# A change to a kernel

A Trainium2 kernel in Tile for eight cores. Each change is traced through the code before it is run; then its result is given, and at the end why.

## The inputs

From the reference program:

~~~python
kernel_name = 'mk_prb_d2_jaxref_r8_ee9512'
~~~

The reference program's inputs, by name, type and shape, before any split over the cores:

~~~text
L0_attn_x: bfloat16 [8, 512, 128]
L0_attn_kernel: bfloat16 [3, 16, 128, 64]
L0_attn_WO: bfloat16 [1, 1024, 128]
L0_ffn_W_r: bfloat16 [128, 128]
L0_ffn_W_k: bfloat16 [128, 128]
L0_ffn_W_v: bfloat16 [128, 128]
L0_ffn_mu_r: bfloat16 [128]
L0_ffn_mu_k: bfloat16 [128]
L1_attn_Wq: bfloat16 [256, 128]
L1_attn_Wk: bfloat16 [256, 128]
L1_attn_Wv: bfloat16 [128, 128]
L1_attn_Wo: bfloat16 [128, 128]
L1_attn_gamma: bfloat16 [16]
L1_attn_beta: bfloat16 [16]
L1_ffn_router_w: bfloat16 [8, 128]
L1_ffn_w1: bfloat16 [8, 128, 512]
L1_ffn_b1: bfloat16 [8, 512]
L1_ffn_w2: bfloat16 [8, 512, 128]
L1_ffn_b2: bfloat16 [8, 128]
~~~

## The kernel

This version passes the check below. Parts that the changes do not touch are left out, as marked.

~~~python
import concourse.bass as bass
import concourse.tile as tile
from concourse import mybir
from concourse.masks import make_identity
F32 = mybir.dt.float32
BF = mybir.dt.bfloat16
I32 = mybir.dt.int32
ALU = mybir.AluOpType
ACT = mybir.ActivationFunctionType
AX = mybir.AxisListType
ET = mybir.EngineType
S = 512
C = 128
H0 = 16
D0 = 64
E = 8
HID = 512
CAP = 129
ROUNDS = 7
# ... lines 20 to 23 left out
def kernel(tc, ins, outs):
    nc = tc.nc
    out = outs[0]
    x_in = ins["L0_attn_x"]
    V, A, T, G = nc.vector, nc.scalar, nc.tensor, nc.gpsimd
    with (
# ... lines 30 to 41 stand in the diff
            return ap.rearrange("p a b -> p (a b)")
        x_sb = cp.tile([128, 4, C], BF, name="x_sb")
        ker = ins["L0_attn_kernel"]
        wq = cp.tile([128, H0, D0], BF, name="wq")
        wk = cp.tile([128, H0, D0], BF, name="wk")
        wv = cp.tile([128, H0, D0], BF, name="wv")
# ... lines 48 to 51 left out
        nc.sync.dma_start(out=wk[:, 0:HG], in_=kv[1][:, 0:HG])
        nc.scalar.dma_start(out=wq[:, HG:], in_=kv[0][:, HG:])
        nc.sync.dma_start(out=wk[:, HG:], in_=kv[1][:, HG:])
        nc.sync.dma_start(out=wv[:, 0:8], in_=kv[2][:, 0:8])
        nc.sync.dma_start(out=wv[:, 8:16], in_=kv[2][:, 8:16])
        wsm = cp.tile([128, 3, C], BF, name="wsm")
# ... lines 58 to 67 stand in the diff
            nc.sync.dma_start(out=wo0[64 * hh:64 * hh + 64, :, :], in_=wo_v[hh])
        w1qk = cp.tile([128, 4, C], BF, name="w1qk")
        nc.sync.dma_start(out=w1qk[:, 0:2, :], in_=ins["L1_attn_Wq"].rearrange("(i p) c -> p i c", p=128))
        nc.sync.dma_start(out=w1qk[:, 2:4, :], in_=ins["L1_attn_Wk"].rearrange("(i p) c -> p i c", p=128))
        w1vo = cp.tile([128, 2, C], BF, name="w1vo")
        nc.sync.dma_start(out=w1vo[:, 0, :], in_=ins["L1_attn_Wv"][:, :])
        nc.sync.dma_start(out=w1vo[:, 1, :], in_=ins["L1_attn_Wo"][:, :])
        rw = cp.tile([E, C], BF, name="rw")
        nc.sync.dma_start(out=rw[:], in_=ins["L1_ffn_router_w"][:, :])
        w1 = cp.tile([128, E, HID], BF, name="w1")
        w1b = cp.tile([128, E, HID], BF, name="w1b")
        w1_v = ins["L1_ffn_w1"].rearrange("e d h -> d e h")
        nc.sync.dma_start(out=w1[:], in_=w1_v)
        nc.sync.dma_start(out=w1b[:], in_=w1_v[127:128].to_broadcast([128, E, HID]))
        w2 = cp.tile([128, E, 4, C], BF, name="w2")
        nc.sync.dma_start(out=w2[:], in_=ins["L1_ffn_w2"].rearrange("e (k p) d -> p e k d", p=128))
        b2p = cp.tile([128, C], BF, name="b2p")
        ms = tc.manual_schedule(engines={ET.PE, ET.Activation, ET.DVE, ET.Pool})
        ms.__enter__()
        ident = cp.tile([128, 128], BF, name="ident")
        make_identity(nc, ident[:])
        nhalf = cp.tile([128, 4], F32, name="nhalf")
        G.memset(nhalf[:], -0.5)
        onesf = cp.tile([128, 128], F32, name="onesf")
# ... lines 92 to 97 stand in the diff
        def sumsq(grp):
            hs = slice(0, HG) if grp == 0 else slice(HG, H0)
            n = (HG if grp == 0 else H0 - HG) * D0
            for i, w in enumerate([wq, wk]):
                junk = wp.tile([128, 1024], BF, name="junk", tag="junk")
                A.activation(out=junk[:, 0:n], in_=flat(w[:, hs]), func=ACT.Square, accum_out=ssq[:, grp, i:i + 1])
        def guard(grp):
            p = mm()
# ... lines 106 to 108 left out
        def both():
            V.tensor_tensor(out=safe[:, 2:3], in0=safe[:, 0:1], in1=safe[:, 1:2], op=ALU.mult)
        sumsq(0)
        def ln_stats(src, n):
            st = wp.tile([128, 4, 6], F32, name="st")
            mv = wp.tile([128, 4, 2], F32, name="mv")
# ... lines 115 to 118 left out
            ve = wp.tile([128, 4], F32, name="ve")
            V.tensor_scalar(out=ve[:, 0:n], in0=mv[:, 0:n, 1], scalar1=1e-5, scalar2=None, op0=ALU.add)
            rs = wp.tile([128, 4], F32, name="rs")
            G.tensor_tensor(out=rs[:, 0:n], in0=ve[:, 0:n], in1=nhalf[:, 0:n], op=ALU.pow)
            return mv, rs
        def ln_apply(src, n, mv, rs, xn):
            for t in range(n):
                V.tensor_scalar(out=xn[:, t, :], in0=src[t], scalar1=mv[:, t, 0:1], scalar2=rs[:, t:t + 1], op0=ALU.subtract, op1=ALU.mult)
        wqs = cp.tile([128, H0, D0], BF, name="wqs")
# ... lines 128 to 135 stand in the diff
        ln_apply(src0, 4, mv0, rs0, xn)
        sumsq(1)
        tp = mmb()
        for t in range(4):
            T.transpose(tp[:, 128 * t:128 * t + 128], xn[:, t, :], ident[:])
        V.tensor_copy(out=xnT[:, 2:2 + S], in_=tp[:])
        xcur = xnT[:, 2:2 + S]
        SC = 1.0 / (D0 * D0 * H0)
        v_sb = cp.tile([128, 4, H0, D0 + 1], BF, name="v_sb")
        G.memset(v_sb[:, :, :, D0:D0 + 1], 1.0)
# ... lines 146 to 169 stand in the diff
            scs[u] = []
            for c in range(2):
                sc = big()
                for w in range(2):
                    kt = 2 * c + w
                    for hh in range(2):
                        lo = 64 * hh
                        T.matmul(sc[:, hh, 256 * w:256 * w + 256], lhsT=kT[lo:lo + 64, j, 128 * kt:128 * kt + 128], rhs=qT[lo:lo + 64, j, 256 * half:256 * half + 256], start=True, stop=True)
                scs[u].append(sc)
        def expo(u):
            eT = wp.tile([128, 2, 2, 512], BF, name="eT", tag="eT", bufs=3)
            for c in range(2):
# ... lines 182 to 221 stand in the diff
        def fold_o():
            G.tensor_scalar(out=flat(wos[:]), in0=flat(wo0[:]), scalar1=safe[:, 2:3], scalar2=None, op0=ALU.mult)
        def pool_consts():
# ... lines 225 to 234 stand in the diff
            G.memset(v1[:, :, :, 8:9], 1.0)
            G.memset(b2p[:], 0.0)
            for e in range(E):
                nc.gpsimd.dma_start(out=b2p[16 * e:16 * e + 1, :], in_=ins["L1_ffn_b2"][e:e + 1, :])
# ... lines 239 to 254 stand in the diff
        om = cp.tile([128, 2], F32, name="om")
        mur, muk, gam, bet = (cols[:, i:i + 1] for i in range(4))
        def columns():
            for i in range(2):
                V.tensor_copy(out=grow[:, i], in_=rows[:, 2 * C + 16 * i:2 * C + 16 * i + 16].unsqueeze(1).to_broadcast([1, 8, 16]))
            p = mm()
            for i, r in enumerate([rows[:, 0:C], rows[:, C:2 * C], flat(grow[:, 0]), flat(grow[:, 1])]):
                T.matmul(p[:, i:i + 1], lhsT=r, rhs=ones1[:], start=True, stop=True)
            V.tensor_copy(out=cols[:], in_=p[:, 0:4])
            for o in range(2):
                V.tensor_scalar(out=gb[:, o, :], in0=cols[:, 2:4], scalar1=par[:, o:o + 1], scalar2=None, op0=ALU.mult)
            V.tensor_scalar(out=om[:], in0=cols[:, 0:2], scalar1=-1.0, scalar2=1.0, op0=ALU.mult, op1=ALU.add)
        wrT = cp.tile([128, 2, C], BF, name="wrT")
        wkT = cp.tile([128, 2, C], BF, name="wkT")
        wvT = cp.tile([128, C], BF, name="wvT")
        def ffn_weights():
            t_ = mmb()
            for i in range(3):
                T.transpose(t_[:, 128 * i:128 * i + 128], wsm[:, i, :], ident[:])
            for i, (mu, w) in enumerate([(mur, wrT), (muk, wkT)]):
                V.tensor_scalar(out=w[:, 0, :], in0=t_[:, 128 * i:128 * i + 128], scalar1=mu, scalar2=None, op0=ALU.mult)
                V.tensor_scalar(out=w[:, 1, :], in0=t_[:, 128 * i:128 * i + 128], scalar1=om[:, i:i + 1], scalar2=None, op0=ALU.mult)
            V.tensor_scalar(out=wvT[:], in0=t_[:, 256:384], scalar1=0.5, scalar2=None, op0=ALU.mult)
        th = cp.tile([128, 512], F32, name="th")
        kr = cp.tile([128, 512], BF, name="kr")
# ... lines 280 to 290 stand in the diff
            T.matmul(kp[:], lhsT=wkT[:, 1, :], rhs=xnT[:, 1:1 + S], start=False, stop=True)
            V.tensor_scalar(out=kr[:], in0=kp[:], scalar1=0.0, scalar2=None, op0=ALU.max)
            G.tensor_tensor(out=ka[:], in0=kr[:], in1=kr[:], op=ALU.mult)
        def ffn_v():
            vp = mm()
            for t in range(4):
                T.matmul(vp[:, 128 * t:128 * t + 128], lhsT=ka[:, 128 * t:128 * t + 128], rhs=wvT[:], start=True, stop=True)
            V.scalar_tensor_tensor(out=resid[:], in0=th[:], scalar=1.0, in1=vp[:], op0=ALU.add, op1=ALU.mult)
        w1qkT = cp.tile([128, 4 * C], BF, name="w1qkT")
        wvo = cp.tile([128, 264], BF, name="wvo")
        def l1_weights_a():
            p = mm()
            for i in range(4):
                T.matmul(p[:, 128 * i:128 * i + 128], lhsT=w1qk[:, i, :], rhs=cent[:], start=True, stop=True)
            V.tensor_copy(out=w1qkT[:], in_=p[:])
        def l1_weights_b():
            t_ = mmb()
            for i in range(2):
                T.transpose(t_[:, 128 * i:128 * i + 128], w1vo[:, i, :], ident[:])
            T.transpose(t_[:, 256:264], rw[:], ident[0:8, 0:8])
            V.tensor_copy(out=wvo[:], in_=t_[:, 0:264])
        flag = cp.tile([1, 1], I32, name="flag")
        def set_flag():
            V.tensor_scalar(out=flag[:], in0=safe[0:1, 2:3], scalar1=-1.0, scalar2=1.0, op0=ALU.mult, op1=ALU.add)
        def fallback(fv):
# ... lines 316 to 319 left out
            with tc.If(fv == 1, preferred_fallthrough_block=False):
                with tc.For_i(0, 8 * 128, 128) as woff, tc.For_i(0, S, 128) as toff:
# ... lines 322 to 337 left out
                    for hh in range(2):
# ... lines 339 to 352 left out
                        for kt in range(4):
                            T.matmul(a_[:, 0:65], lhsT=pT[:, 128 * kt:128 * kt + 128], rhs=vs[:, kt, 65 * hh:65 * hh + 65], start=(kt == 0), stop=(kt == 3))
                        rec = wp.tile([128, 1], F32, name="recs", bufs=1)
                        V.reciprocal(out=rec[:], in_=a_[:, 64:65])
                        V.tensor_scalar(out=aps_[:, lo_:lo_ + 64], in0=a_[:, 0:64], scalar1=rec[:], scalar2=None, op0=ALU.mult)
                    tp_ = mmb()
                    T.transpose(tp_[:, 0:128], aps_[:], ident[:])
                    aT = wp.tile([128, 128], BF, name="aT", bufs=1)
                    V.tensor_copy(out=aT[:], in_=tp_[:, 0:128])
                    p = mm()
                    T.matmul(p[:, 0:128], lhsT=aT[:], rhs=ws[:, 2, :], start=True, stop=True)
                    V.tensor_tensor(out=xrf[:, bass.ds(toff, 128)], in0=xrf[:, bass.ds(toff, 128)], in1=p[:, 0:128], op=ALU.add)
        x1 = cp.tile([128, 4, C], F32, name="x1")
        x2T = cp.tile([128, S], BF, name="x2T")
        x2o = cp.tile([128, S], BF, name="x2o")
        xn2 = cp.tile([128, 4, C], BF, name="xn2")
        pr = cp.tile([128, S], F32, name="pr")
        qn = cp.tile([128, 2, 2, S], BF, name="qn")
        kn = cp.tile([128, 2, S], BF, name="kn")
        yat = cp.tile([128, 4, 128], BF, name="yat")
        yT = cp.tile([128, S], BF, name="yT")
        hT = cp.tile([128, E, 4, S], BF, name="hT")
        lnst = {}
        def cs(h):
# ... lines 377 to 389 stand in the diff
        def l1_x2T(h):
            t_ = mmb()
            for t in range(2):
# ... lines 393 to 426 stand in the diff
            for t in range(2):
                T.matmul(p[:, t, :], lhsT=x2T[:, 256 * h + 128 * t:256 * h + 128 * t + 128], rhs=w1qkT[:], start=True, stop=True)
            sq = wp.tile([128, 2, 512], BF, name="sq", tag="sq")
            A.activation(out=sq[:], in_=p[:], func=ACT.Square, scale=0.25)
            qks[h] = (p, sq)
        def qk_stats(h):
            p, sq = qks[h]
            va = wp.tile([128, 64], F32, name="va")
            V.tensor_reduce(out=va[:], in_=sq[:].rearrange("p t (g f) -> p (t g) f", f=16), axis=AX.X, op=ALU.add)
            V.tensor_scalar(out=va[:], in0=va[:], scalar1=1e-5, scalar2=None, op0=ALU.add)
            yy = wp.tile([128, 64], F32, name="yy")
# ... lines 438 to 444 stand in the diff
                G.tensor_tensor(out=yy[:], in0=yy[:], in1=t1[:], op=ALU.mult)
            qks[h] = (p, yy)
        def qk_norm(h):
            p, yy = qks[h]
# ... lines 449 to 468 stand in the diff
                T.matmul(p[:, 128 * t:128 * t + 128], lhsT=x2T[:, 256 * h + 128 * t:256 * h + 128 * t + 128], rhs=wvo[:, 0:128], start=True, stop=True)
            V.tensor_copy(out=v1[:, 2 * h:2 * h + 2, :, 0:8], in_=p[:, 0:256].rearrange("p (t n d) -> p t n d", t=2, n=16))
        def expert(e, h):
            p = big()
            pv = p[:].rearrange("p a (b c) -> p (a b) c", b=2)
            for k in range(4):
                T.matmul(pv[:, k, :], lhsT=w1[:, e, 128 * k:128 * k + 128], rhs=x2o[:, cs(h)], start=True, stop=True)
            A.activation(out=hT[:, e, :, cs(h)], in_=pv, func=ACT.Gelu)
        sqs = {}
        def sqtile(h, hf, gp, kind):
            t0 = 2 * h
            if kind == "d":
                n, blocks = 256, [(0, t0, t0, 1), (128, t0 + 1, t0 + 1, 1)]
            elif kind == "l":
                n, blocks = 128, [(0, t0, t0 + 1, 1)]
            else:
                n, blocks = 256, [(0, kind, t0, 2)]
            p = big()
            for o in range(2):
                for col, st, q0, nq in blocks:
                    for w in range(2):
                        r0 = 32 * (2 * gp + w)
                        T.matmul(p[:, w, o * n + col:o * n + col + 128 * nq], lhsT=kn[r0:r0 + 32, hf, 128 * st:128 * st + 128], rhs=qn[r0:r0 + 32, hf, o, 128 * q0:128 * (q0 + nq)], start=True, stop=True)
            s_ = wp.tile([128, 2, 2, n], BF, name="s%s" % kind, tag="s%s" % kind)
            A.activation(out=s_[:].rearrange("p a b c -> p a (b c)"), in_=p[:, :, 0:2 * n], func=ACT.Square, scale=0.25)
            if kind == "d":
                sv = s_[:].rearrange("p a b (t c) -> p (a b t) c", c=128)
                G.affine_select(out=sv, in_=sv, pattern=[[0, 8], [1, 128]], compare_op=ALU.is_ge, fill=0.0, base=0, channel_multiplier=-1)
            sqs[h, hf, gp, kind] = s_
        def sqav(h, hf, gp, a):
            t0 = 2 * h
            d, l_ = sqs[h, hf, gp, "d"], sqs[h, hf, gp, "l"]
            for w in range(2):
                for o in range(2):
                    hd = 8 * hf + 2 * (2 * gp + w) + o
                    for t in range(2):
                        for st in range(t0 + t + 1):
                            if st < t0:
                                l = sqs[h, hf, gp, st][:, w, o, 128 * t:128 * t + 128]
                            elif st == t0 + t:
                                l = d[:, w, o, 128 * t:128 * t + 128]
                            else:
# ... lines 511 to 517 stand in the diff
            V.reciprocal(out=den[:], in_=den[:])
            V.tensor_tensor(out=yat[:, 2 * h:2 * h + 2].rearrange("p t (n d) -> p t n d", d=8), in0=a[:, :, :, 0:8], in1=den[:].unsqueeze(3).to_broadcast([128, 2, 16, 8]), op=ALU.mult)
            t_ = mmb()
            for t in range(2):
                T.transpose(t_[:, 128 * t:128 * t + 128], yat[:, 2 * h + t], ident[:])
            V.tensor_copy(out=yT[:, cs(h)], in_=t_[:, 0:256])
        lo = cp.tile([128, 1], F32, name="lo")
        thr = cp.tile([128, 1], F32, name="thr")
        cmpj = cp.tile([128, S], BF, name="cmpj")
        def search(r):
            if r == 0:
                V.memset(lo[:], 0.0)
                V.tensor_copy(out=thr[:], in_=jst[:, 0:1])
            cnt = wp.tile([128, 1], F32, name="cnt")
            V.tensor_scalar(out=cmpj[:], in0=pr[:], scalar1=thr[:], scalar2=0.0, op0=ALU.is_ge, op1=ALU.add, accum_out=cnt[:])
            ind = wp.tile([128, 1], BF, name="ind")
            V.tensor_scalar(out=ind[:], in0=cnt[:], scalar1=float(CAP) - 0.5, scalar2=None, op0=ALU.is_ge)
            n = mm()
            T.matmul(n[:, 0:1], lhsT=bdf, rhs=ind[:], start=True, stop=True)
            V.scalar_tensor_tensor(out=lo[:], in0=n[:, 0:1], scalar=float(17.0 ** -(r + 1)), in1=lo[:], op0=ALU.mult, op1=ALU.add)
            if r + 1 < ROUNDS:
                V.tensor_tensor(out=thr[:], in0=lo[:], in1=jst[:, r + 1:r + 2], op=ALU.add)
        gT = cp.tile([128, S], BF, name="gT")
        gt = cp.tile([128, 4, E], F32, name="gt")
        def gates():
            V.scalar_tensor_tensor(out=gT[:], in0=pr[:], scalar=lo[:], in1=pr[:], op0=ALU.is_ge, op1=ALU.mult)
            t_ = mmb()
            for t in range(4):
                T.transpose(t_[:, 128 * t:128 * t + 128], gT[:, 128 * t:128 * t + 128], ident[:])
            V.tensor_copy(out=gt[:], in_=t_[:].rearrange("p (t e j) -> p t e j", t=4, e=8)[:, :, :, 0])
        mine = cp.tile([128, 4, C], BF, name="mine")
        def attn_add(h):
            p = mm()
            for t in range(2):
                c0 = 256 * h + 128 * t
                T.matmul(p[:, 128 * t:128 * t + 128], lhsT=yT[:, c0:c0 + 128], rhs=wvo[:, 128:256], start=True, stop=False)
                T.matmul(p[:, 128 * t:128 * t + 128], lhsT=gT[:, c0:c0 + 128], rhs=b2p[:], start=False, stop=True)
            x1h = flat(x1[:, 2 * h:2 * h + 2])
            V.tensor_tensor(out=x1h, in0=p[:, 0:256], in1=x1h, op=ALU.add)
        def ypair(h, e0):
            p = big()
            for w in range(2):
                for t in range(2):
                    c0 = 256 * h + 128 * t
                    for k in range(4):
                        T.matmul(p[:, w, 128 * t:128 * t + 128], lhsT=hT[:, e0 + w, k, c0:c0 + 128], rhs=w2[:, e0 + w, k, :], start=(k == 0), stop=(k == 3))
            for w in range(2):
# ... lines 565 to 586 stand in the diff
            return lambda: projq(j)
# ... lines 588 to 696 stand in the diff
~~~

## The check

Each version is built for the chip and then run in the instruction-level simulator with its race detector on. The run must end, and the outputs must be finite and agree with the reference within bounds. A version can fail by a data race, a semaphore race, a deadlock, NaN or inf, wrong values, a read of memory that it has not written, or a refusal by the build. The simulator fills memory that was never written with NaN and refuses most reads of bytes that still belong to an earlier tile. Tile gives a tile its slot at its first write; tiles of one tag take their slots in the order in which the code first writes them, while other ready work may be reordered; a deadlock over slots is found when the kernel is built.

## Change 1, to the kernel above

~~~diff
--- before.py
+++ after.py
@@ -30,12 +30,12 @@
         tc.sbuf_pool(name="const", bufs=1) as cp,
         tc.sbuf_pool(name="work", bufs=2) as wp,
         tc.psum_pool(name="psA", bufs=3) as psA,
-        tc.psum_pool(name="psM", bufs=2) as psM,
+        tc.psum_pool(name="psM", bufs=1) as psM,
     ):
-        def mm():
-            return psM.tile([128, 512], F32, name="mm", tag="mm")
-        def mmb():
-            return psM.tile([128, 512], BF, name="mmb", tag="mm")
+        def mm(tag="y"):
+            return psM.tile([128, 512], F32, name="mm", tag=tag)
+        def mmb(tag="y"):
+            return psM.tile([128, 512], BF, name="mmb", tag=tag)
         def big():
             return psA.tile([128, 2, 512], F32, name="sc", tag="sc")
         def flat(ap):
@@ -58,10 +58,10 @@
         for i, n in enumerate(["L0_ffn_W_r", "L0_ffn_W_k", "L0_ffn_W_v"]):
             nc.sync.dma_start(out=wsm[:, i, :], in_=ins[n][:, :])
         rows = cp.tile([1, 2 * C + 32], BF, name="rows")
-        nc.sync.dma_start(out=rows[:, 0:C], in_=ins["L0_ffn_mu_r"][None, :])
-        nc.sync.dma_start(out=rows[:, C:2 * C], in_=ins["L0_ffn_mu_k"][None, :])
-        nc.sync.dma_start(out=rows[:, 2 * C:2 * C + 16], in_=ins["L1_attn_gamma"][None, :])
-        nc.sync.dma_start(out=rows[:, 2 * C + 16:2 * C + 32], in_=ins["L1_attn_beta"][None, :])
+        nc.gpsimd.dma_start(out=rows[:, 0:C], in_=ins["L0_ffn_mu_r"][None, :])
+        nc.gpsimd.dma_start(out=rows[:, C:2 * C], in_=ins["L0_ffn_mu_k"][None, :])
+        nc.gpsimd.dma_start(out=rows[:, 2 * C:2 * C + 16], in_=ins["L1_attn_gamma"][None, :])
+        nc.gpsimd.dma_start(out=rows[:, 2 * C + 16:2 * C + 32], in_=ins["L1_attn_beta"][None, :])
         wo0 = cp.tile([128, 8, C], BF, name="wo0")
         wo_v = ins["L0_attn_WO"][0].rearrange("(d j hh) m -> hh d j m", j=8, hh=2)
         for hh in range(2):
@@ -92,6 +92,21 @@
         G.memset(onesf[:], 1.0)
         xnT = cp.tile([128, S + 2], BF, name="xnT")
         G.memset(xnT[:, 0:2], 0.0)
+        ones1 = cp.tile([1, 1], BF, name="ones1")
+        identf = cp.tile([128, 128], F32, name="identf")
+        bd = cp.tile([128, 8, 16], BF, name="bd")
+        bdf = flat(bd[:])
+        cent = cp.tile([128, 128], BF, name="cent")
+        par = cp.tile([128, 2], F32, name="par")
+        wide = cp.tile([128, 8], F32, name="wide")
+        jst = cp.tile([128, ROUNDS], F32, name="jst")
+        jv = cp.tile([128, 1], F32, name="jv")
+        ii = cp.tile([128, 1], I32, name="ii")
+        m127 = cp.tile([128, 2], F32, name="m127")
+        G.memset(bd[:], 1.0)
+        G.affine_select(out=bd[:], in_=bd[:], pattern=[[-16, 8], [0, 16]], compare_op=ALU.is_ge, fill=0.0, base=0, channel_multiplier=1)
+        G.affine_select(out=bd[:], in_=bd[:], pattern=[[16, 8], [0, 16]], compare_op=ALU.is_ge, fill=0.0, base=15, channel_multiplier=-1)
+        G.iota(ii[:], pattern=[[0, 1]], base=0, channel_multiplier=1)
         ssq = cp.tile([128, 2, 2], F32, name="ssq")
         safe = cp.tile([128, 3], F32, name="safe")
         lim = -1.0 if FORCE_SAFE else 2.0 * GUARD * 65536.0 / 128.0
@@ -128,8 +143,19 @@
         def fold_q(grp, eng):
             hs = slice(0, HG) if grp == 0 else slice(HG, H0)
             eng.tensor_scalar(out=flat(wqs[:, hs]), in0=flat(wq[:, hs]), scalar1=safe[:, grp:grp + 1], scalar2=None, op0=ALU.mult)
+        def dve_consts():
+            V.scalar_tensor_tensor(out=cent[:], in0=bdf, scalar=-1.0 / 16, in1=ident[:], op0=ALU.mult, op1=ALU.add)
+            V.tensor_copy(out=wide[:], in_=bd[:, :, 0])
+            for o in range(2):
+                V.tensor_reduce(out=par[:, o:o + 1], in_=wide[:, o:8:2], axis=AX.X, op=ALU.add)
+            V.tensor_scalar(out=ii[:], in0=ii[:], scalar1=15, scalar2=None, op0=ALU.bitwise_and)
+            V.tensor_copy(out=jv[:], in_=ii[:])
+            V.tensor_scalar(out=jv[:], in0=jv[:], scalar1=1.0, scalar2=None, op0=ALU.add)
+            for r in range(ROUNDS):
+                V.tensor_scalar(out=jst[:, r:r + 1], in0=jv[:], scalar1=float(17.0 ** -(r + 1)), scalar2=None, op0=ALU.mult)
         src0 = [x_sb[:, t, :] for t in range(4)]
         mv0, rs0 = ln_stats(src0, 4)
+        dve_consts()
         guard(0)
         fold_q(0, V)
         xn = cp.tile([128, 4, C], BF, name="xn0")
@@ -146,24 +172,28 @@
         qT = cp.tile([128, 8, S], BF, name="qT")
         kT = cp.tile([128, 8, S], BF, name="kT")
         attnT = cp.tile([128, 8, S], BF, name="attnT")
+        pend = []
         def projq(j):
             p = mm()
             T.matmul(p[:], lhsT=flat(wqs[:, 2 * j:2 * j + 2, :]), rhs=xcur, start=True, stop=True)
-            V.tensor_copy(out=qT[:, j, :], in_=p[:])
+            pend.append(lambda: V.tensor_copy(out=qT[:, j, :], in_=p[:]))
         def projk(j):
             p = mm()
             T.matmul(p[:], lhsT=flat(wk[:, 2 * j:2 * j + 2, :]), rhs=xcur, start=True, stop=True)
-            (A.copy if j == 0 else V.tensor_copy)(out=kT[:, j, :], in_=p[:])
+            pend.append(lambda: (A.copy if j == 0 else V.tensor_copy)(out=kT[:, j, :], in_=p[:]))
+        def projv(kt):
+            p = mm()
+            T.matmul(p[:], lhsT=xnT[:, 2 + 128 * kt:2 + 128 * kt + 128], rhs=flat(wv[:, 8:16, :]), start=True, stop=True)
+            pend.append(lambda: V.tensor_copy(out=v_sb[:, kt, 8:16, 0:D0], in_=p[:].rearrange("p (a b) -> p a b", a=8)))
+        def copies():
+            while pend:
+                pend.pop(0)()
         def projv2(kt0, copy):
             p = big()
             for w in range(2):
                 T.matmul(p[:, w], lhsT=xnT[:, 2 + 128 * (kt0 + w):130 + 128 * (kt0 + w)], rhs=flat(wv[:, 0:8, :]), start=True, stop=True)
             copy(out=v_sb[:, kt0:kt0 + 2, 0:8, 0:D0], in_=p[:].rearrange("p t (a b) -> p t a b", a=8))
-        def projv(half, kt):
-            p = mm()
-            T.matmul(p[:], lhsT=xnT[:, 2 + 128 * kt:2 + 128 * kt + 128], rhs=flat(wv[:, 8 * half:8 * half + 8, :]), start=True, stop=True)
-            V.tensor_copy(out=v_sb[:, kt, 8 * half:8 * half + 8, 0:D0], in_=p[:].rearrange("p (a b) -> p a b", a=8))
-        units = [(j, h) for j in range(5) for h in range(2)] + [(j, 0) for j in range(5, 8)] + [(j, 1) for j in range(5, 8)]
+        units = [(j, h) for j in range(4) for h in range(2)] + [(j, 0) for j in range(4, 8)] + [(j, 1) for j in range(4, 8)]
         eTs, aps, scs = {}, {}, {}
         def score(u):
             j, half = units[u]
@@ -182,40 +212,35 @@
                 A.activation(out=eT[:, c], in_=scs[u][c][:], func=ACT.Exp, scale=SC)
             eTs[u] = eT
             del scs[u]
-        def av(u):
+        xt = {}
+        def av_pe(u):
             j, half = units[u]
             eT = eTs.pop(u)
-            a = mm()
+            a = mm("x")
+            xt[u] = a
             for hh in range(2):
                 for qt in range(2):
                     o = 65 * (2 * hh + qt)
                     for kt in range(4):
                         lo = 256 * (kt % 2) + 128 * qt
                         T.matmul(a[:, o:o + 65], lhsT=eT[:, kt // 2, hh, lo:lo + 128], rhs=v_sb[:, kt, 2 * j + hh, :], start=(kt == 0), stop=(kt == 3))
-            av4 = a[:, 0:260].rearrange("p (h q c) -> p h q c", h=2, q=2)
+        def av_norm(u):
+            av4 = xt[u][:, 0:260].rearrange("p (h q c) -> p h q c", h=2, q=2)
             rec = wp.tile([128, 2, 2], F32, name="rec", tag="rec")
             V.reciprocal(out=rec[:], in_=av4[:, :, :, D0])
             ap = wp.tile([128, 2, 2 * D0], BF, name="ap", tag="ap", bufs=3)
             V.tensor_tensor(out=ap[:].rearrange("p q (h d) -> p h q d", h=2), in0=av4[:, :, :, 0:D0], in1=rec[:].unsqueeze(3).to_broadcast([128, 2, 2, D0]), op=ALU.mult)
             aps[u] = ap
-        def tpo(u):
-            j, half = units[u]
+        tps = {}
+        def tp_pe(u, host=None):
             ap = aps.pop(u)
-            t_ = mmb()
+            t_ = xt[host][:, 384:512].bitcast(BF) if host is not None else mmb("y")[:, 0:256]
             for q in range(2):
                 T.transpose(t_[:, 128 * q:128 * q + 128], ap[:, q, :], ident[:])
-            V.tensor_copy(out=attnT[:, j, 256 * half:256 * half + 256], in_=t_[:, 0:256])
-        ones1 = cp.tile([1, 1], BF, name="ones1")
-        identf = cp.tile([128, 128], F32, name="identf")
-        bd = cp.tile([128, 8, 16], BF, name="bd")
-        bdf = flat(bd[:])
-        cent = cp.tile([128, 128], BF, name="cent")
-        par = cp.tile([128, 2], F32, name="par")
-        wide = cp.tile([128, 8], F32, name="wide")
-        jst = cp.tile([128, ROUNDS], F32, name="jst")
-        jv = cp.tile([128, 1], F32, name="jv")
-        ii = cp.tile([128, 1], I32, name="ii")
-        m127 = cp.tile([128, 2], F32, name="m127")
+            tps[u] = t_
+        def tp_copy(u):
+            j, half = units[u]
+            V.tensor_copy(out=attnT[:, j, 256 * half:256 * half + 256], in_=tps.pop(u))
         xr = cp.tile([128, 4, C], F32, name="xr")
         v1 = cp.tile([128, 4, 16, 9], BF, name="v1")
         wos = cp.tile([128, 8, C], BF, name="wos")
@@ -225,10 +250,6 @@
             G.memset(ones1[:], 1.0)
             G.tensor_copy(out=xr[:], in_=x_sb[:])
             make_identity(nc, identf[:])
-            G.memset(bd[:], 1.0)
-            G.affine_select(out=bd[:], in_=bd[:], pattern=[[-16, 8], [0, 16]], compare_op=ALU.is_ge, fill=0.0, base=0, channel_multiplier=1)
-            G.affine_select(out=bd[:], in_=bd[:], pattern=[[16, 8], [0, 16]], compare_op=ALU.is_ge, fill=0.0, base=15, channel_multiplier=-1)
-            G.iota(ii[:], pattern=[[0, 1]], base=0, channel_multiplier=1)
             G.memset(m127[:], 1.0)
             G.affine_select(out=m127[:, 0:1], in_=m127[:, 0:1], pattern=[[0, 1]], compare_op=ALU.is_ge, fill=0.0, base=126, channel_multiplier=-1)
             G.affine_select(out=m127[:, 1:2], in_=m127[:, 1:2], pattern=[[0, 1]], compare_op=ALU.is_ge, fill=0.0, base=-127, channel_multiplier=1)
@@ -239,16 +260,6 @@
             for e in range(E):
                 G.tensor_tensor(out=w1[:, e, :], in0=w1[:, e, :], in1=w1b[:, e, :], op=ALU.subtract)
             nc.gpsimd.dma_start(out=w1[127:128, :, :], in_=ins["L1_ffn_b1"][None, :, :])
-        def dve_consts():
-            V.scalar_tensor_tensor(out=cent[:], in0=bdf, scalar=-1.0 / 16, in1=ident[:], op0=ALU.mult, op1=ALU.add)
-            V.tensor_copy(out=wide[:], in_=bd[:, :, 0])
-            for o in range(2):
-                V.tensor_reduce(out=par[:, o:o + 1], in_=wide[:, o:8:2], axis=AX.X, op=ALU.add)
-            V.tensor_scalar(out=ii[:], in0=ii[:], scalar1=15, scalar2=None, op0=ALU.bitwise_and)
-            V.tensor_copy(out=jv[:], in_=ii[:])
-            V.tensor_scalar(out=jv[:], in0=jv[:], scalar1=1.0, scalar2=None, op0=ALU.add)
-            for r in range(ROUNDS):
-                V.tensor_scalar(out=jst[:, r:r + 1], in0=jv[:], scalar1=float(17.0 ** -(r + 1)), scalar2=None, op0=ALU.mult)
         cols = cp.tile([128, 4], F32, name="cols")
         grow = cp.tile([1, 2, 8, 16], BF, name="grow")
         gb = cp.tile([128, 2, 2], F32, name="gb")
@@ -280,11 +291,11 @@
         ka = cp.tile([128, 512], BF, name="ka")
         resid = cp.tile([128, 512], F32, name="resid")
         def ffn_r():
-            zp = mm()
+            zp = mm("y")
             for t in range(4):
                 T.matmul(zp[:, 128 * t:128 * t + 128], lhsT=xnT[:, 2 + 128 * t:130 + 128 * t], rhs=wrT[:, 0, :], start=True, stop=False)
                 T.matmul(zp[:, 128 * t:128 * t + 128], lhsT=xnT[:, 1 + 128 * t:129 + 128 * t], rhs=wrT[:, 1, :], start=False, stop=True)
-            A.activation(out=th[:], in_=zp[:], func=ACT.Tanh, scale=0.5)
+            pend.append(lambda: A.activation(out=th[:], in_=zp[:], func=ACT.Tanh, scale=0.5))
         def ffn_k():
             kp = mm()
             T.matmul(kp[:], lhsT=wkT[:, 0, :], rhs=xcur, start=True, stop=False)
@@ -377,13 +388,17 @@
             return slice(256 * h, 256 * h + 256)
         def base(h):
             G.tensor_tensor(out=flat(xr[:, 2 * h:2 * h + 2]), in0=resid[:, cs(h)], in1=flat(xr[:, 2 * h:2 * h + 2]), op=ALU.add)
-        def l1_wo(h):
-            op = mm()
+        wop = {}
+        def wo_mm(h, js):
+            if h not in wop:
+                wop[h] = [mm(g) for g in (("y",) if h == 0 else ("y",))][0]
+            op = wop[h]
             for t in range(2):
                 lo_ = 256 * h + 128 * t
-                for j in range(8):
+                for j in js:
                     T.matmul(op[:, 128 * t:128 * t + 128], lhsT=attnT[:, j, lo_:lo_ + 128], rhs=wos[:, j, :], start=(j == 0), stop=(j == 7))
-            V.tensor_tensor(out=flat(x1[:, 2 * h:2 * h + 2]), in0=flat(xr[:, 2 * h:2 * h + 2]), in1=op[:, 0:256], op=ALU.add)
+        def wo_add(h):
+            V.tensor_tensor(out=flat(x1[:, 2 * h:2 * h + 2]), in0=flat(xr[:, 2 * h:2 * h + 2]), in1=wop[h][:, 0:256], op=ALU.add)
             lnst[h] = ln_stats([x1[:, 2 * h + t, :] for t in range(2)], 2)
         def l1_norm(h):
             ln_apply([x1[:, 2 * h + t, :] for t in range(2)], 2, *lnst[h], xn2[:, 2 * h:2 * h + 2])
@@ -393,34 +408,37 @@
                 T.transpose(t_[:, 128 * t:128 * t + 128], xn2[:, 2 * h + t, :], ident[:])
             V.tensor_copy(out=x2T[:, cs(h)], in_=t_[:, 0:256])
             V.tensor_scalar(out=x2o[:, cs(h)], in0=t_[:, 0:256], scalar1=m127[:, 0:1], scalar2=m127[:, 1:2], op0=ALU.mult, op1=ALU.add)
-        lgs = {}
-        def l1_router(h):
+        lgs = []
+        def l1_router():
             lp = mm()
-            for t in range(2):
-                T.matmul(lp[:, 8 * t:8 * t + 8], lhsT=x2T[:, 256 * h + 128 * t:256 * h + 128 * t + 128], rhs=wvo[:, 256:264], start=True, stop=True)
-            lpv = lp[:, 0:16].rearrange("p (t e) -> p t e", t=2)
-            mx4 = wp.tile([128, 2], F32, name="mx4")
+            for t in range(4):
+                T.matmul(lp[:, 8 * t:8 * t + 8], lhsT=x2T[:, 128 * t:128 * t + 128], rhs=wvo[:, 256:264], start=True, stop=True)
+            lpv = lp[:, 0:32].rearrange("p (t e) -> p t e", t=4)
+            mx4 = wp.tile([128, 4], F32, name="mx4")
             V.tensor_reduce(out=mx4[:], in_=lpv, axis=AX.X, op=ALU.max)
-            lg = wp.tile([128, 2, E], F32, name="lg")
-            V.tensor_tensor(out=lg[:], in0=lpv, in1=mx4[:].unsqueeze(2).to_broadcast([128, 2, E]), op=ALU.subtract)
+            lg = wp.tile([128, 4, E], F32, name="lg")
+            V.tensor_tensor(out=lg[:], in0=lpv, in1=mx4[:].unsqueeze(2).to_broadcast([128, 4, E]), op=ALU.subtract)
             A.activation(out=lg[:], in_=lg[:], func=ACT.Tanh, scale=0.5)
-            lgs[h] = lg
-        def l1_router2(h):
-            lg = lgs[h]
-            rd = wp.tile([128, 2, E], F32, name="rd")
+            lgs.append(lg)
+        def l1_router2():
+            lg = lgs[0]
+            rd = wp.tile([128, 4, E], F32, name="rd")
             V.tensor_scalar(out=rd[:], in0=lg[:], scalar1=-1.0, scalar2=1.0, op0=ALU.mult, op1=ALU.add)
             V.reciprocal(out=rd[:], in_=rd[:])
             V.scalar_tensor_tensor(out=lg[:], in0=lg[:], scalar=1.0, in1=rd[:], op0=ALU.add, op1=ALU.mult)
-            sm = wp.tile([128, 2], F32, name="sm")
+            sm = wp.tile([128, 4], F32, name="sm")
             V.tensor_reduce(out=sm[:], in_=lg[:], axis=AX.X, op=ALU.add)
             V.reciprocal(out=sm[:], in_=sm[:])
-            prb = wp.tile([128, 2, E, 16], F32, name="prb")
-            for t in range(2):
-                V.tensor_scalar(out=prb[:, t], in0=lg[:, t].unsqueeze(2).to_broadcast([128, E, 16]), scalar1=sm[:, t:t + 1], scalar2=None, op0=ALU.mult)
-            pp = mm()
-            for t in range(2):
+            V.tensor_tensor(out=lg[:], in0=lg[:], in1=sm[:].unsqueeze(2).to_broadcast([128, 4, E]), op=ALU.mult)
+            prb = wp.tile([128, 4, E, 16], F32, name="prb")
+            V.tensor_copy(out=prb[:], in_=lg[:].unsqueeze(3).to_broadcast([128, 4, E, 16]))
+            lgs.append(prb)
+        def l1_router3():
+            prb = lgs[1]
+            pp = mm("x")
+            for t in range(4):
                 T.transpose(pp[:, 128 * t:128 * t + 128], flat(prb[:, t]), identf[:])
-            V.tensor_copy(out=pr[:, cs(h)], in_=pp[:, 0:256])
+            V.tensor_copy(out=pr[:], in_=pp[:])
         qks = {}
         def qk_proj(h):
             p = big()
@@ -438,7 +456,7 @@
             t1 = wp.tile([128, 64], F32, name="t1")
             V.tensor_scalar(out=t1[:].bitcast(I32), in0=va[:].bitcast(I32), scalar1=1, scalar2=None, op0=ALU.arith_shift_right)
             G.tensor_scalar(out=yy[:].bitcast(I32), in0=t1[:].bitcast(I32), scalar1=-1.0, scalar2=float(0x5F3759DF), op0=ALU.mult, op1=ALU.add)
-            for _ in range(3):
+            for _ in range(2):
                 G.tensor_tensor(out=t1[:], in0=yy[:], in1=yy[:], op=ALU.mult)
                 G.tensor_tensor(out=t1[:], in0=t1[:], in1=va[:], op=ALU.mult)
                 G.tensor_scalar(out=t1[:], in0=t1[:], scalar1=-0.5, scalar2=1.5, op0=ALU.mult, op1=ALU.add)
@@ -449,20 +467,19 @@
             qk = wp.tile([128, 2, 512], BF, name="qk", tag="qk")
             V.tensor_tensor(out=qk[:].rearrange("p t (g f) -> p (t g) f", f=16), in0=p[:].rearrange("p t (g f) -> p (t g) f", f=16), in1=yy[:].unsqueeze(2).to_broadcast([128, 64, 16]), op=ALU.mult)
             qks[h] = qk
-        def qk_out(h):
+        def qk_out(h, z):
             qk = qks[h]
-            for z in range(2):
-                t_ = mmb()
-                tv = t_[:].rearrange("p (i t c) -> p i t c", i=2, t=2)
-                for i in range(2):
-                    for t in range(2):
-                        T.transpose(tv[:, i, t, :], qk[:, t, 256 * z + 128 * i:256 * z + 128 * i + 128], ident[:])
-                tf = t_[:].rearrange("p (i c) -> p i c", i=2)
-                if z == 0:
-                    for o in range(2):
-                        V.tensor_scalar(out=qn[:, :, o, cs(h)], in0=tf, scalar1=gb[:, o, 0:1], scalar2=gb[:, o, 1:2], op0=ALU.mult, op1=ALU.add)
-                else:
-                    V.tensor_scalar(out=kn[:, :, cs(h)], in0=tf, scalar1=gam, scalar2=bet, op0=ALU.mult, op1=ALU.add)
+            t_ = mmb()
+            tv = t_[:].rearrange("p (i t c) -> p i t c", i=2, t=2)
+            for i in range(2):
+                for t in range(2):
+                    T.transpose(tv[:, i, t, :], qk[:, t, 256 * z + 128 * i:256 * z + 128 * i + 128], ident[:])
+            tf = t_[:].rearrange("p (i c) -> p i c", i=2)
+            if z == 0:
+                for o in range(2):
+                    V.tensor_scalar(out=qn[:, :, o, cs(h)], in0=tf, scalar1=gb[:, o, 0:1], scalar2=gb[:, o, 1:2], op0=ALU.mult, op1=ALU.add)
+            else:
+                V.tensor_scalar(out=kn[:, :, cs(h)], in0=tf, scalar1=gam, scalar2=bet, op0=ALU.mult, op1=ALU.add)
         def l1_v(h):
             p = mm()
             for t in range(2):
@@ -511,7 +528,7 @@
                                 l = l_[:, w, o, :]
                             T.matmul(a[:, t, hd, :], lhsT=l, rhs=v1[:, st, hd, :], start=(st == 0), stop=(st == t0 + t))
         def avtile():
-            return mm()[:, 0:288].rearrange("p (t n c) -> p t n c", t=2, n=16)
+            return mm("x")[:, 0:288].rearrange("p (t n c) -> p t n c", t=2, n=16)
         def l1_attn_out(h, a):
             den = wp.tile([128, 2, 16], F32, name="den")
             V.tensor_scalar(out=den[:], in0=a[:, :, :, 8], scalar1=1e-5, scalar2=None, op0=ALU.add)
@@ -565,22 +582,27 @@
                 for t in range(2):
                     dst = mine if e0 + w == E - 1 else x1
                     V.scalar_tensor_tensor(out=dst[:, 2 * h + t, :], in0=p[:, w, 128 * t:128 * t + 128], scalar=gt[:, 2 * h + t, e0 + w:e0 + w + 1], in1=x1[:, 2 * h + t, :], op0=ALU.mult, op1=ALU.add)
-        def gather(h, eng):
-            every = cp.tile([128, 8, 2 * C], BF, name="every%d" % h)
+        def gather(t0, n, eng):
+            every = cp.tile([128, 8, n * C], BF, name="every%d" % t0)
             with tc.collective(replica_groups=[list(range(8))], shared_outs=[every[:]], sems=1) as cc:
                 (recv,) = cc.sems
-                cc.remote_dma_broadcast_einops(every[:], flat(mine[:, 2 * h:2 * h + 2]), remote_sem=recv, repeat="R p f -> S p R f")
+                cc.remote_dma_broadcast_einops(every[:], flat(mine[:, t0:t0 + n]), remote_sem=recv, repeat="R p f -> S p R f")
                 cc.wait_inc(recv, 16, acquire=[every[:]])
             ov = out.rearrange("r (t p) c -> p r t c", p=128)
-            for r in range(8):
-                eng(r).dma_start(out=ov[:, r, 2 * h:2 * h + 2], in_=every[:, r, :].rearrange("p (t c) -> p t c", t=2))
+            for r in range(0, 8, 2):
+                for t in range(n):
+                    eng(r).dma_start(out=ov[:, r:r + 2, t0 + t], in_=every[:, r:r + 2, 128 * t:128 * t + 128])
         projq(0)
-        projk(0)
+        copies()
+        p = mm("x")
+        T.matmul(p[:], lhsT=flat(wk[:, 0:2, :]), rhs=xcur, start=True, stop=True)
+        A.copy(out=kT[:, 0, :], in_=p[:])
         projv2(0, A.copy)
         projv2(2, V.tensor_copy)
         score(0)
         guard(1)
         both()
+        set_flag()
         fold_q(1, G)
         pool_consts()
         def q(j):
@@ -588,109 +610,128 @@
         def k(j):
             return lambda: projk(j)
         def v(kt):
-            return lambda: projv(1, kt)
+            return lambda: projv(kt)
         fills = {
             0: ([q(1)], [k(1)]),
-            1: ([q(2)], []),
-            2: ([k(2)], [v(0)]),
-            3: ([q(3)], []),
-            4: ([k(3)], [v(1)]),
-            5: ([q(4)], [v(2)]),
-            6: ([k(4)], [v(3)]),
-            7: ([q(5)], [k(5)]),
-            8: ([q(6)], []),
-            9: ([k(6)], [q(7)]),
-            10: ([k(7)], [fold_o, dve_consts]),
-            11: ([], [set_flag, columns, ffn_weights]),
-            12: ([], [ffn_k, ffn_r, l1_weights_a]),
-            13: ([], [ffn_v, l1_weights_b]),
-            14: ([], [lambda: l1_wo(0)]),
-            15: ([lambda: l1_norm(0)], [lambda: l1_x2T(0)]),
+            1: ([q(2)], [v(0)]),
+            2: ([k(2)], []),
+            3: ([q(3)], [v(1)]),
+            4: ([k(3)], [q(4)]),
+            5: ([k(4)], [v(2)]),
+            6: ([q(5)], [k(5)]),
+            7: ([q(6)], [k(6)]),
+            8: ([v(3)], [q(7)]),
+            9: ([k(7)], []),
+            10: ([columns], [fold_o]),
+            11: ([ffn_weights], [l1_weights_a]),
+            12: ([l1_weights_b, ffn_k], [ffn_r]),
+            13: ([ffn_v, lambda: base(0), lambda: base(1)], []),
+            14: ([], []),
+            15: ([], []),
         }
         for u in range(16):
-            if u == 12:
+            if u == 10:
                 fv = nc.values_load(flag[0:1, 0:1], min_val=0, max_val=1)
                 fallback(fv)
+            expo(u)
+            if u == 15:
+                l1_norm(0)
+            if u >= 1:
+                av_pe(u - 1)
             if u == 14:
-                base(0)
-                base(1)
-            expo(u)
-            if u >= 2:
-                tpo(u - 2)
-            if u >= 1:
-                av(u - 1)
+                wo_mm(0, range(8))
             for f in fills[u][0]:
                 f()
+            if u >= 2:
+                tp_pe(u - 2, u - 1)
+            if u == 15:
+                l1_x2T(0)
             if u + 1 < 16:
                 score(u + 1)
+            if u >= 1:
+                av_norm(u - 1)
+            copies()
+            if u >= 2:
+                tp_copy(u - 2)
+            if u == 14:
+                wo_add(0)
             for f in fills[u][1]:
                 f()
-        av(15)
-        tpo(14)
+            copies()
         expert(0, 0)
-        tpo(15)
-        l1_wo(1)
+        av_pe(15)
+        tp_pe(14, 15)
+        av_norm(15)
+        tp_copy(14)
         expert(1, 0)
+        tp_pe(15)
+        tp_copy(15)
+        wo_mm(1, range(8))
+        wo_add(1)
+        expert(2, 0)
         qk_proj(0)
+        expert(3, 0)
+        l1_v(0)
+        qk_stats(0)
+        expert(4, 0)
         l1_norm(1)
         l1_x2T(1)
-        qk_stats(0)
-        l1_router(0)
-        l1_router(1)
-        expert(2, 0)
+        expert(5, 0)
+        l1_router()
+        l1_router2()
+        expert(6, 0)
+        qk_norm(0)
+        l1_router3()
+        expert(7, 0)
+        search(0)
         qk_proj(1)
-        l1_router2(0)
-        l1_router2(1)
-        expert(3, 0)
-        search(0)
-        qk_norm(0)
-        expert(4, 0)
+        qk_out(0, 0)
         search(1)
-        qk_stats(1)
-        qk_out(0)
-        l1_v(0)
-        expert(5, 0)
-        search(2)
-        expert(6, 0)
-        qk_norm(1)
-        expert(7, 0)
-        search(3)
-        qk_out(1)
-        l1_v(1)
+        qk_out(0, 1)
         blocks = [(hf, gp) for hf in range(2) for gp in range(2)]
         a = avtile()
+        mid = {0: [lambda: search(2)], 1: [lambda: qk_stats(1), lambda: search(3)], 2: [lambda: l1_v(1)], 3: [lambda: search(4), lambda: qk_norm(1)]}
         for i, b in enumerate(blocks):
             for kind in ["d", "l"]:
                 sqtile(0, *b, kind)
             if i > 0:
                 sqav(0, *blocks[i - 1], a)
-            if 4 + i < ROUNDS:
-                search(4 + i)
-        for kind in ["d", 0, 1, "l"]:
-            sqtile(1, *blocks[0], kind)
+            for f in mid[i]:
+                f()
+        expert(0, 1)
+        qk_out(1, 0)
+        expert(1, 1)
+        qk_out(1, 1)
         sqav(0, *blocks[3], a)
         l1_attn_out(0, a)
-        gates()
+        search(5)
+        expert(2, 1)
         a = avtile()
-        ys = {0: [], 1: [lambda: attn_add(0), lambda: ypair(0, 0)], 2: [lambda: ypair(0, 2)], 3: [lambda: ypair(0, 4)]}
+        ys = {
+            0: [lambda: search(6)],
+            1: [gates, lambda: attn_add(0), lambda: ypair(0, 0)],
+            2: [lambda: ypair(0, 2), lambda: ypair(0, 4)],
+            3: [lambda: ypair(0, 6), lambda: ypair(1, 0)],
+        }
         for i, b in enumerate(blocks):
+            for kind in ["d", 0, 1, "l"]:
+                sqtile(1, *b, kind)
             if i > 0:
-                for kind in ["d", 0, 1, "l"]:
-                    sqtile(1, *b, kind)
                 sqav(1, *blocks[i - 1], a)
             for f in ys[i]:
                 f()
-        expert(0, 1)
-        expert(1, 1)
+        expert(3, 1)
         sqav(1, *blocks[3], a)
+        expert(4, 1)
+        gather(0, 2, lambda r: nc.sync)
         l1_attn_out(1, a)
-        ypair(0, 6)
-        gather(0, lambda r: nc.sync)
         attn_add(1)
-        for e in range(2, E, 2):
-            expert(e, 1)
-            expert(e + 1, 1)
-            ypair(1, e - 2)
+        ypair(1, 2)
+        expert(5, 1)
+        expert(6, 1)
+        ypair(1, 4)
+        expert(7, 1)
         ypair(1, 6)
-        gather(1, lambda r: nc.sync if r % 2 == 0 else nc.scalar)
+        gather(2, 1, lambda r: nc.sync)
+        gather(3, 1, lambda r: nc.scalar if r % 4 else nc.sync)
         ms.__exit__(None, None, None)
~~~

### Trace

1. Hunks, in diff order:
 - PSUM pool `psM`: `bufs=2` with one tag becomes `bufs=1` with tags "x" and "y".
 - `rows` is loaded on the gpsimd queue.
 - The tiles `bd`, `ii` and others, with their Pool writers, move up; `dve_consts` moves before `guard(0)`.
 - `projq`, `projk` and `projv` defer their copies through `pend`; `units` is reordered.
 - `av` and `tpo` split into PE and DVE halves; transposes land in columns 384:512 of an "x" tile.
 - `ffn_r` is deferred; `l1_wo` splits into `wo_mm` and `wo_add`.
 - The router covers four token tiles; Newton steps go 3 to 2; `qk_out` takes `z`.
 - `avtile` uses "x"; `gather` takes `t0, n`.
 - The main schedule is rewritten; the fallback moves from u=12 to u=10.

2. PSUM space. `big()` is 2×512×4 = 4096 B, or two banks; three buffers take six. "x" and "y" take one bank each. 6+2 = 8 banks, exactly full. The Trainium skill (PSUM) gives 8 banks of 2 KiB, so it fits.

3. SBUF. `every` was 2×4096 B per partition and is now 4096+2048+2048, the same total. The doubled `prb` adds 1024 B per buffer over two buffers, and the small router tiles add little. Growth is small.

4. Early constants. `G.memset(bd...)`, two selects and `G.iota(ii...)` precede `dve_consts()`. It reads `bdf`, `ident`, `bd` and `ii`, all written earlier on Pool. `ones1`, `identf` and `m127` are still written in `pool_consts`; their first reads are `columns` (u=10), `l1_router3` and `l1_x2T(0)` (u=15), all later. Moving the `rows` DMAs changes only the issuer. Closed.

5. Deferred copies against one "y" slot. With PE, ACT, DVE and Pool in written order, a second "y" write before the first tile's reader is written would deadlock if that reader is queued behind work that needs the second tile. Is there such a place?
 - Preamble: `projq(0)`, then `copies()`. K for j=0 uses "x", read at once by `A.copy`. `guard(1)` finds `pend` empty.
 - u=0: q(1), copies, k(1), copies.
 - u=8: v(3), copies, q(7), copies.
 - u=12: `l1_weights_b` and `ffn_k` read their tiles inside themselves; `ffn_r` pends alone and the second `copies()` issues the tanh.
 - u=13: `ffn_v` reads its own tile.
 - u=14: `wo_mm(0)` takes "y"; until `wo_add(0)` there are only `tp_pe(12, 13)`, hosted in "x", and `score(15)`.
 - u=15: `l1_x2T(0)` reads its own tile.
 No list holds two pending tiles. Each lambda closes over its own call's `p` and `j`. Closed.

6. The "x" slot. At u: `av_pe(u-1)` writes columns 0:260, `tp_pe(u-2, u-1)` writes columns 384:512, then `av_norm(u-1)` and `tp_copy(u-2)` read. The next "x" write is `av_pe(u)` in the next iteration. At u=2: xt[1] hosts the transpose of aps[0], made by `av_norm(0)` at u=1. At u=15: xt[14] hosts unit 13. After the loop, xt[15] hosts unit 14 and unit 15 uses "y". PE waits only for DVE work written before it.

7. Can the transpose spoil attention sums in the bank? The skill's PSUM page says a bf16 transpose clears the bank's bits and overwrites only its own words. All `av_pe` groups have had `stop=True` by then, so no accumulation remains. 128 fp32 columns are 256 BF columns; each transpose starts at an even BF column with an even count, so pairs are aligned words. Input and output are both BF. This needs `bitcast` to widen the last dimension from 128 to 256; the printed kernel otherwise bitcasts only equal widths, so some doubt stays on the build. PE and DVE accesses to this bank belong to one tile and are ordered by its tracking.

8. Readiness of Q, K and V. j=1: first `score(2)` at u=1, with q and k at u=0. j=2: score at u=3, q at 1, k at 2. j=3: at u=5, with 3 and 4. j=4: at u=7, with 4 and 5. j=5: at u=8, both at 6. j=6: at u=9, both at 7. j=7: `score(11)` at u=10, q at 8, k at 9. Heads 8 to 15 are first read by `av_pe(8)` at u=9; v(0..3) are copied at u=1, 3, 5 and 8. All precede.

9. `wo_mm(0)` at u=14 reads half 0 for every j. Those units are 0, 2, 4, 6, 8, 9, 10 and 11; `tp_copy(11)` is at u=13. `wos` comes from `fold_o` at u=10, and `base` runs at u=13 after `ffn_v` wrote `resid`. `wo_mm(1)` follows `tp_copy(15)`. Closed.

10. Fallback at u=10. `set_flag` now follows `both()`, so the flag is written. No "x" or "y" tile is live there: u=9 read all of them. `scs[10]` holds two big tiles, as one unit's scores did at u=12. Inside the printed tail, `a_`, `tp_` and `p` are used one after another. The deciding lines 322 to 337 and 339 to 352 are left out, so two live "mm" tiles there cannot be excluded, nor shown.

11. Big slots around `qk_proj(0)`. Its tile lives from after `expert(2,0)` to `qk_norm(0)` after `expert(6,0)`. Would strict rotation give its slot to `expert(5,0)`? Slots come from a free pool, and each expert tile is freed by its Gelu, so two slots keep turning. `qk_proj(1)` lives likewise until `mid[3]`; the sqtiles in between are freed by their Square. Closed.

12. Router. `l1_router` reads all of `x2T` after `l1_x2T(1)`. Shapes [128,4,8], `mx4` [128,4] and `prb` [128,4,8,16] agree; four fp32 transposes fill one bank and `pr` takes 512 columns. The "x" tile is read before `a` is first written in `sqav`.

13. Newton. Two steps from the 0x5F3759DF seed take a relative error near 3.4e-2 to about 1.8e-3, then 5e-6, far below bf16 rounding. Harmless.

14. Tail order. Searches 0,1; 2,3,4 in `mid`; 5; 6 in `ys[0]`; `gates` in `ys[1]`. All seven are there. `qk_out(1, ...)` precedes `sqtile(1, ...)`, and `l1_v(1)` precedes `sqav(1, ...)`. Sd slots: at each trip block i is written and block i-1 read, so two buffers suffice; `sqav(0, *blocks[3], a)` precedes the h=1 tiles. The first `a` is read by `l1_attn_out(0, a)` before the second is written.

15. `ypair(1, 0)` now runs before `attn_add(1)`. Both add into `x1`, and `l1_norm(1)` has already read it, so the sum is the same. Experts 0 and 1 of half 1 precede it; 2 and 3 precede `ypair(1,2)`; 4 and 5 precede `ypair(1,4)`; 6 and 7 precede `ypair(1,6)`.

16. Gathers. `mine[:, 0:2]` is complete after `ypair(0, 6)` in `ys[3]`, before `gather(0, 2, ...)`. Tiles 2 and 3 follow `ypair(1, 6)`. Each has its own `every` tile and semaphore entry. Output APs are [128,2,128] on both sides; r = 0,2,4,6 and t0 + t = 0..3 cover every block once.

17. Weighing. No printed line yields a race, a slot cycle or an unwritten read. The riskiest new access is the transpose into `xt[host][:, 384:512]`, closed by the finished groups and by `tp_copy(u - 2)` before the next `av_pe`. What remains is the unseen fallback under one "y" slot and the widening `bitcast`. The forecast is a pass.

Verdict before the run: it passes the check (chance of passing: 77 in 100).

### Result

The version passed the check.

## Why change 1 passed

A near version deadlocked:

~~~text
concourse.bass_interp.DeadlockException: Deadlock detected!
Tile mmb_1062 (needed by I-1063, InstMatmult from kernel.py::320) is waiting for a slot of tag 'y' of pool 'psM' (bufs=1); all of that tag's slots are held by mm_1045.
If the tiles on a line above must be live at the same time, raise bufs= for their tag or give some of them another tag.
Core 0, ins I-1064, InstMatmult from kernel.py::320 deadlocked waiting for instruction I-1063, InstMatmult from kernel.py::320 to start in instruction I-1064
Core 0, ins I-1065, InstMatmult from kernel.py::321 deadlocked waiting for instruction I-1063, InstMatmult from kernel.py::320 to start in instruction I-1065
[cut]
~~~

From that version to this one:

~~~diff
--- before.py
+++ after.py
@@ -625,7 +625,7 @@
             10: ([columns], [fold_o]),
             11: ([ffn_weights], [l1_weights_a]),
-            12: ([], [ffn_r]),
-            13: ([ffn_k], []),
-            14: ([l1_weights_b], []),
+            12: ([l1_weights_b, ffn_k], [ffn_r]),
+            13: ([ffn_v, lambda: base(0), lambda: base(1)], []),
+            14: ([], []),
             15: ([], []),
         }
@@ -635,8 +635,4 @@
                 fallback(fv)
             expo(u)
-            if u == 13:
-                ffn_v()
-                base(0)
-                base(1)
             if u == 15:
                 l1_norm(0)
~~~

The riskiest place is the one-slot tag "y" under the written engine order. `wo_mm(0, range(8))` holds "y" at u=14 until `wo_add(0)` reads it on DVE. Between them the passing version takes no "y" tile: `14: ([], [])`, and `tp_pe(u - 2, u - 1)` uses the host tile in "x".

The near version had `14: ([l1_weights_b], [])`. Its `t_ = mmb()` takes "y" after `wo_mm`. The transposes wait for the slot, the copy to `wvo` waits for them, and `wo_add(0)`, the slot's last reader, stands behind that copy on DVE. That is a cycle.

The message names "y", bufs=1 and holder mm_1045. It does not name the functions, but its source lines do. Counting back from "lines 316 to 319 left out", the looped transposes of `l1_weights_b` and the `rw` one are lines 309 and 310 of the kernel before the change; the hunk header `-280,11 +291,11` moves them down by 11, to 320 and 321. The holder fits `wo_mm(0, range(8))`, the "y" tile written just before: mmb_1062 leaves 16 ids (1046 to 1061) after mm_1045, the 2×8 matmuls of `wo_mm`. This version puts `l1_weights_b` at u=12, where `wvo` is copied before the next "y" tile. The other lines that differ do not touch this cycle: they put `ffn_k` before `ffn_v`, which in the near version read `ka` at u=13 ahead of the `ffn_k` that writes it, a separate fault.

The deciding rule comes from the message and the code: on a one-slot tag, the holder's last reader must not be queued behind work needing the next tile.

On a chip. No chip run of this version is shown, and a pass in the simulator leaves that open.

The trace in hindsight. The forecast was right, and step 5 decided it: it walked the "y" tag and found nothing taking it between `wo_mm(0)` and `wo_add(0)`. One wording there is false: "until `wo_add(0)` there are only `tp_pe(12, 13)`, hosted in "x", and `score(15)`". `av_norm(13)`, `copies()` and `tp_copy(12)` also stand there; none takes "y". The last sentence of step 6 is too narrow as well: the first "x" tile, K for j=0, is read by `A.copy` on ACT, so `av_pe(0)` waits for ACT work, also written before it. The result settles the widening `bitcast` of step 7 and the slot doubt of step 10, which rested on left-out fallback lines.

To carry over. When PSUM tiles share a one-slot tag under a manual schedule, list every first write of that tag between a tile's first write and its last reader, including the helpers called from a fill table.
